# A change to a kernel

A Trainium2 kernel in raw Bass. Each change is traced through the code before it is run; then its result is given, and at the end why.

## The inputs

From the reference program:

~~~python
kernel_name = 'mk_adj_preln_d2_adj_r2_9f16a1'
~~~

The reference program's inputs, by name, type and shape:

~~~text
x: float32 [2048, 512]
adj: float32 [2048, 2048]
L0_gnn_W_seq: float32 [512, 512]
L0_gnn_a1: float32 [32]
L0_gnn_a2: float32 [32]
L0_gnn_W_out: float32 [512, 512]
L0_gnn_b_out: float32 [512]
L1_gnn_W_q: float32 [512, 512]
L1_gnn_b_q: float32 [512]
L1_gnn_W_k: float32 [512, 512]
L1_gnn_b_k: float32 [512]
L1_gnn_W_v: float32 [512, 512]
L1_gnn_b_v: float32 [512]
~~~

## The kernel

This version passes the check below. Parts that the changes do not touch are left out, as marked.

~~~python
from contextlib import ExitStack
import concourse.bass as bass
from concourse import mybir
ALU = mybir.AluOpType
ACT = mybir.ActivationFunctionType
AX_X = mybir.AxisListType.X
F32 = mybir.dt.float32
I32 = mybir.dt.int32
U32 = mybir.dt.uint32
BF16 = mybir.dt.bfloat16
P = 128
N = 2048
D = 512
T = N // P
C = D // P
H = 16
DH = D // H
# ... lines 18 to 28 left out
LONE_RANK = 13 * P + P // 2
ORDER = [11, 12, 13, 14, 15, 0, 6, 1, 7, 2, 8, 3, 9, 4, 10, 5]
SLOTS = [sum(n > t for n in SLOT_TILES) for t in ORDER]
FIRST_SLOT = [sum(SLOTS[:k]) for k in range(T + 1)]
NSLOT = FIRST_SLOT[T] - 4
EARLY = 12
RING = 20
FULL = 4 + 1
SEQ = [0, 1, 6, 8, 10, 5, 2, 7, 3, 9, 4, 11, 12, 13, 14, 15]
TURN = {t: k for k, t in enumerate(SEQ)}
AHEAD = {0: 0, 1: 1, 6: 2, 8: 4, 10: 6, 2: 8, 3: 9}
AHEAD_SLOTS = [(t, s) for t in AHEAD for s in range(SLOTS[t])]
LATE = {5: 0, 7: 8, 9: 13, 11: 17, 12: 0, 14: 2, 13: 4, 15: 8}
FREED_BY = {12: 5, 14: 5, 13: 5, 15: 7}
H1T_FREE = {2: 2, 3: 2, 4: 3, 5: 3, 6: 4, 7: 4, 8: 6, 9: 8}
GROUPS = [(6, 8, 10), (5,), (7,), (9,), (11,), (12, 14), (13, 15)]
# ... lines 45 to 51 stand in the diff
U_SEQ = [k for k in range(T) if k != NO_SLOT]
U_NO = {k: i for i, k in enumerate(U_SEQ)}
U_AT = {3: 0, 4: 1, 5: 2, 6: 3, 7: 4, 8: 5, 9: 6, 11: 7, 13: 8, 14: 9}
LONE0 = ORDER.index(LONE_RANK // P)
LONE = T - LONE_RANK // P
LN = N - LONE_RANK
PAD = LONE * P - LN
SIGNS = 12
DX = D + 1
HALF = D // 2 + 1
W2 = 2 * (DH + 1)
SHARED = max(2 * T * 3 * W2 + T * LONE * P, RING * SGR + 3 * D)
PAY = TOP + 2 + H
CAPS = [N + 1.0] + [float(P * SLOT_TILES[TOP - 1 - c]) for c in range(1, TOP)]
MASKS = 6 + TOP
LAG = 6
# ... lines 68 to 81 left out
def build(nc, x, adj, w_seq_d, a1_d, a2_d, w_out_d, b_out_d, wq_d, bq_d, wk_d, bk_d, wv_d, bv_d, out):
    ctx = ExitStack()
    with ctx:
        def sb(name, shape, dt=F32, stack=ctx):
            return stack.enter_context(nc.sbuf_tensor(name, shape, dt))
        def sem(name):
            return ctx.enter_context(nc.semaphore(name))
        psum = ctx.enter_context(nc.psum_tensor("psum", [P, 8, 512], F32))
        bank = [psum[:, i, :] for i in range(8)]
# ... lines 91 to 97 left out
        w_out = sb("w_out", [P, C, D])
# ... lines 99 to 118 left out
        hT = sb("hT", [P, 2, D])
# ... lines 120 to 123 left out
        x_loaded = [sem(f"x_loaded{b}") for b in range(XR)]
        adj_loaded = [sem(f"adj_loaded{b}") for b in range(AR)]
        wseq_loaded, a_loaded, wqk_loaded, wv_loaded, wout_loaded, vec_loaded = (
            sem(k) for k in "wseq_loaded a_loaded wqk_loaded wv_loaded wout_loaded vec_loaded".split())
        id_set, const_ready, masks_ready, before_set = (sem(k) for k in "id_set const_ready masks_ready before_set".split())
        warm_set, a_spread, a_set = (sem(k) for k in "warm_set a_spread a_set".split())
        wa_ready, a_ready, head_set, wt_tr, wt_copied, wa_mm, u_ready, hot_set, s1_set, s1_mm, s1_copied = (
            sem(k) for k in "wa_ready a_ready head_set wt_tr wt_copied wa_mm u_ready hot_set s1_set s1_mm s1_copied".split())
        var_ready, rstd_ready, ln_ready, h_done, tr_done, hT_done, mm_done, seq_copied = (
            sem(k) for k in "var_ready rstd_ready ln_ready h_done tr_done hT_done mm_done seq_copied".split())
        adj_squared, adj_searched, seq_stored = (sem(k) for k in "adj_squared adj_searched seq_stored".split())
        dve_step, act_step = sem("dve_step"), sem("act_step")
        hot_ready, count_mm, count_ready, place_mm, rank_ready, rec_stored, tab_loaded = (
            sem(k) for k in "hot_ready count_mm count_ready place_mm rank_ready rec_stored tab_loaded".split())
        max_tr, diag_ready, max_mm, bad_ready, bad_mm, shift_ready = (
            sem(k) for k in "max_tr diag_ready max_mm bad_ready bad_mm shift_ready".split())
        exp_done, rows_set, ub_ready = (sem(k) for k in "exp_done rows_set ub_ready".split())
        deg_ready, values_bad, lone_set, running, pool_step, sums_of = (
            sem(k) for k in "deg_ready values_bad lone_set running pool_step sums_of".split())
        rep_ready, qk_mm, qk_copied, wv_tr, wv_copied = (
            sem(k) for k in "rep_ready qk_mm qk_copied wv_tr wv_copied".split())
# ... lines 145 to 153 left out
        a_row = sb("a_row", [1, 2, DH], stack=first)
        own_dim = sb("own_dim", [P, DH], stack=first)
        a_own = sb("a_own", [P, 2, DH], stack=first)
# ... lines 157 to 173 left out
        before = sb("before", [P, P], stack=first)
# ... lines 175 to 194 left out
        with block:
            @block.sync
            def _(sp):
# ... lines 198 to 213 left out
                for t in range(1, T):
# ... lines 215 to 228 left out
                    if t == 11:
                        load_w(w_out, w_out_d, "(c p) n -> p c n", wout_loaded)
                sp.wait_ge(wout_loaded, 16)
            @block.gpsimd
            def _(pool):
# ... lines 234 to 242 left out
                pool.affine_select(out=own_head[:, :, :], in_=own_head[:, :, :], compare_op=ALU.is_ge, fill=0.0,
                                   base=0, pattern=[[P, C], [-DH, H]], channel_multiplier=1).then_inc(head_set, 1)
                pool.wait_ge(head_set, 2)
                pool.affine_select(out=own_head[:, :, :], in_=own_head[:, :, :], compare_op=ALU.is_ge, fill=0.0,
                                   base=DH - 1, pattern=[[-P, C], [DH, H]], channel_multiplier=-1).then_inc(head_set, 1)
# ... lines 248 to 259 left out
                def rows_of(i, b, w):
# ... lines 261 to 263 left out
                    step(pool.tensor_tensor(rest, b, high, ALU.subtract))
                    pool.tensor_copy(bias_rows[0:1, i, 0:w], high[0:1, :])
                    pool.tensor_copy(bias_rows[32:33, i, 0:w], rest_high[32:33, :])
                    step(pool.tensor_tensor(bias_rows[64:65, i, 0:w], rest[64:65, :], rest_high[64:65, :], ALU.subtract))
# ... lines 268 to 316 left out
                step(pool.tensor_tensor(s1_rest, s1, high, ALU.subtract))
                pool.tensor_copy(s1_parts[:, :, 1, :], rest_high)
                pool.tensor_tensor(s1_parts[:, :, 2, :], s1_rest, rest_high, ALU.subtract).then_inc(s1_set, 1)
# ... lines 320 to 325 left out
            def _(act):
# ... lines 327 to 340 left out
                def copy_hT(t):
# ... lines 342 to 344 left out
                    act.activation(hT[:, t % 2, :], bank[t % 2], ACT.Copy).then_inc(hT_done, 1)
                def copy_seq(t):
                    act.wait_ge(mm_done, t + 1)
                    act.activation(seq_all[:, t, :].rearrange("p (b n) -> p b n", b=2),
                                   psum[:, 2 + 2 * (t % 2):4 + 2 * (t % 2), 0:SX // 2], ACT.Copy).then_inc(seq_copied, 1)
                def copy_qk(i):
# ... lines 351 to 353 left out
                    act.activation(target[:, 0:HALF], bank[b][:, 0:HALF], ACT.Copy)
                    act.activation(target[:, HALF:DX], bank[b + 1][:, 0:DX - HALF], ACT.Copy).then_inc(qk_copied, 1)
                def copy_wv(m):
                    act.wait_ge(wv_tr, m + 1)
                    act.activation(wv_t[:, m, :], bank[4 + m], ACT.Copy).then_inc(wv_copied, 1)
# ... lines 359 to 367 left out
                for k in range(2):
                    last = act.activation(a_mat[:, :, k, :], own_head[:, :, :], ACT.Copy, scale=a_col[:, k:k + 1])
                last.then_inc(a_ready, 1)
                for m in range(C):
                    act.wait_ge(wt_tr, m + 1)
                    act.activation(w_t[:, m, :], bank[2 + m], ACT.Copy).then_inc(wt_copied, 1)
# ... lines 374 to 376 left out
                act.activation(w_seq[:, :, D:SX], bank[6][:, 0:C * 2 * H].rearrange("p (c n) -> p c n", c=C), ACT.Copy).then_inc(wa_ready, 1)
                for t in range(T):
# ... lines 379 to 382 left out
                    if t == 4:
                        act.wait_ge(before_set, 2)
                        act.activation(before_b[:, :], before[:, :], ACT.Copy).then_inc(u_ready, 1)
                    if t == 2:
                        act.wait_ge(vec_loaded, 2 * 16)
                        act.wait_ge(const_ready, 1)
                        for c in range(C):
                            act.activation(bq_rep[:, c, :], ones[:, :], ACT.Copy, scale=bq_col[:, c:c + 1])
                        act.activation(w_k[:, :, D], bk_col[:, :], ACT.Copy).then_inc(rep_ready, 1)
# ... lines 392 to 404 left out
                act.activation(s1t, bank[3][0:3 * H, 0:LN], ACT.Copy).then_inc(s1_copied, 1)
            @block.vector
            def _(dve):
# ... lines 408 to 431 left out
                step(dve.tensor_reduce(own_dim[:, :], ident[:, :].rearrange("p (q d) -> p d q", d=DH), AX_X, ALU.add))
# ... lines 433 to 435 left out
                step(dve.tensor_tensor(a_own[:, :, :], bank[7][:, 0:2 * DH].rearrange("p (k d) -> p k d", k=2),
                                       own_dim[:, :].unsqueeze(1).to_broadcast([P, 2, DH]), ALU.mult))
# ... lines 438 to 456 left out
                dve.tensor_tensor(hot[:, :, :], deg_c[:, :].unsqueeze(1).to_broadcast([P, TOP, T]),
# ... lines 458 to 485 left out
                dve.tensor_tensor(shift[:, :, :], seq_all[:, :, D:D + H], s2_max[:, :].unsqueeze(1).to_broadcast([P, T, H]),
                                  ALU.subtract).then_inc(shift_ready, 1)
# ... lines 488 to 491 left out
            def _(pe):
                def transposes(t):
                    pe.wait_ge(h_done, t + 1)
                    if t >= 2:
                        pe.wait_ge(hT_done, t - 1)
                    for c in range(C):
                        last = pe.transpose(bank[t % 2][:, c * P:(c + 1) * P], h_t[:, t % 2, c * P:(c + 1) * P], ident[:, :])
                    last.then_inc(tr_done, 1)
                def products(t):
# ... lines 501 to 503 left out
                    for c in range(C):
                        for i in range(2):
                            last = pe.matmul(bank[2 + 2 * (t % 2) + i][:, 0:SX // 2], hT[:, t % 2, c * P:(c + 1) * P],
# ... lines 507 to 513 left out
                pe.matmul(bank[7][:, 0:2 * DH], ones[0:1, :], a_row[:, :, :].rearrange("p k d -> p (k d)")).then_inc(a_spread, 1)
# ... lines 515 to 561 left out
                pe.matmul(bank[1][:, 0:P], count_b[:, :].to_broadcast([P, P]), before_b[:, :], start=False, stop=True).then_inc(place_mm, 1)
# ... lines 563 to 590 left out
def sparse_layers(nc, v):
    ctx = ExitStack()
    (x, out, psum, bank, ident, ones, seq_all, w_out, w_qk, wv_t, bias_rows, ones_b, bout_bc, bv_bc, u_bias_bc, h_t, hT, power, w_seq,
     tab, s2_max, bd, neg_s2, slot_no, seq_dram, h1_dram, record_dram, rank, pick, s1t,
     rec_stored, tab_loaded, seq_stored) = (v[k] for k in (
         "x out psum bank ident ones seq_all w_out w_qk wv_t bias_rows ones_b bout_bc bv_bc u_bias_bc h_t hT power w_seq "
         "tab s2_max bd neg_s2 slot_no seq_dram h1_dram record_dram rank pick s1t "
         "rec_stored tab_loaded seq_stored").split())
    with ctx:
        def sb(name, shape, dt=F32, stack=ctx):
            return stack.enter_context(nc.sbuf_tensor("s_" + name, shape, dt))
        def sem(name):
            return ctx.enter_context(nc.semaphore("s_" + name))
# ... lines 604 to 614 left out
        lone = sb("lone", [P, LONE, D])
# ... lines 616 to 620 left out
        a_fac = sb("a_fac", [P, LONE, H])
        c_fac = sb("c_fac", [P, LONE, H])
        x_got = sem("x_got")
        prep_step, fac_ready, fac_exp, tot_mm = (sem(k) for k in "prep_step fac_ready fac_exp tot_mm".split())
        bc_done, sign_done, twos_done, pad_set, r1_done, r2_done, mm_done, evac_done = (
            sem(k) for k in "bc_done sign_done twos_done pad_set r1_done r2_done mm_done evac_done".split())
# ... lines 627 to 633 left out
        split = [carve(T * 3 * W2).rearrange("p (t k w) -> p t k w", t=T, k=3) for _ in range(2)]
        ind = [carve(T * LONE * P // 2).bitcast(BF16).rearrange("p (t n) -> p t n", t=T) for _ in range(2)]
        assert at <= SHARED
        ev = x1[:, T // 2:T, :].rearrange("p t n -> p (t n)")[:, 0:H * LONE * W2].rearrange("p (h k w) -> p h k w", h=H, k=LONE)
        rec = sb("rec", [P, H, LONE, 1], stack=lone_ctx)
        at = 0
        late = carve(RING * SGR).rearrange("p (s n) -> p s n", n=SGR)
        spare = [carve(D) for _ in range(3)]
        assert at <= SHARED
        h_acc = spare[2]
        e = [bout_bc[:, :], u_bias_bc[:, 0:D]]
        early = sb("early", [P, EARLY, SGR], stack=lone_ctx)
        near_rank = sb("near_rank", [P, FIRST_SLOT[T]], U32, stack=lone_ctx)
        rank_stored = sem("rank_stored")
        sc = sb("sc", [P, NSLOT, H], stack=lone_ctx)
        top = sb("top", [P, T, H], stack=lone_ctx)
# ... lines 650 to 656 stand in the diff
            return max(H1T_FREE.get(k, 1) - 1, 0)
        u_all = seq_all
        def G(t):
            n = SLOTS[t]
            if t in AHEAD:
                return early[:, AHEAD[t]:AHEAD[t] + n, :]
            return late[:, LATE[t]:LATE[t] + n, :]
        def h1_no(t):
            return t + (t < NO_SLOT)
        def u_bank(t):
            return 6 if U_NO[t] % 2 else 4
        got = [sem(f"got_{t}") for t in range(T)]
        sc_ready, sc_exp, hid_ready, hid_tr, hidT_done, proj_done, elu_exp, x1_ready, var_ready, rstd_ready, ln_ready, h1_done = (
            sem(k) for k in "sc_ready sc_exp hid_ready hid_tr hidT_done proj_done elu_exp x1_ready var_ready rstd_ready ln_ready h1_done".split())
        h1_tr, h1T_done, u_done, u_copied, elu_in, summed, lone_done = (
            sem(k) for k in "h1_tr h1T_done u_done u_copied elu_in summed lone_done".split())
        h1_stored = [sem(f"h1_stored{i}") for i in range(2)]
        x_late = [sem(f"x_late{t}") for t in range(T - X_EARLY)]
        h_sum_mm = sem("h_sum_mm")
        z_ready, z_exp, agg_ready, a_tr, aT_done, o_done, o_added, dot_done, base_ready, sums_ready, weights_ready, none_set = (
            sem(k) for k in "z_ready z_exp agg_ready a_tr aT_done o_done o_added dot_done base_ready sums_ready weights_ready none_set".split())
        out_stored = sem("out_stored")
        z, zq, zp = (hT[:, 1, k * T * TOP:(k + 1) * T * TOP].rearrange("p (t s) -> p t s", t=T) for k in range(3))
        zc, zm, e0, den, z_t = (hT[:, 1, 3 * T * TOP + k * T:3 * T * TOP + (k + 1) * T] for k in range(5))
        none = sb("none", [P, 1], stack=lone_ctx)
# ... lines 682 to 692 stand in the diff
        with_slots = [sum(SLOTS[t] > 0 for t in SEQ1[:p]) for p in range(T + 1)]
        FLAT_ROWS = RING * SG // D
        ROWS_EARLY = FLAT_ROWS + C + LONE + 1
        ROWS_AGAIN = ROWS_EARLY + EARLY - 4
        def row(t, s):
            k = ROW1[t] + s
            if k >= ROWS_AGAIN:
                k -= ROWS_AGAIN
            if k < FLAT_ROWS:
                return shared[:, k * D:(k + 1) * D]
            if k < FLAT_ROWS + C:
                return w_out[:, k - FLAT_ROWS, :]
            if k < FLAT_ROWS + C + LONE:
                return lone[:, k - FLAT_ROWS - C, :]
            if k < ROWS_EARLY:
                return bv_bc[:, :]
            return early[:, 4 + k - ROWS_EARLY, 0:D]
        tot = [psum[:, 4 + 2 * k:6 + 2 * k, 0:H // 2 * (DH + 1)].rearrange("p b (h w) -> p b h w", h=H // 2) for k in range(2)]
        def acc(i):
            return psum[:, 2 * i:2 * i + 2, :].rearrange("p b (two w) -> p (b two) w", two=2)[:, 0:LONE, :]
# ... lines 713 to 715 left out
        with block:
            @block.vector
            def _(dve):
                step = chain(dve, prep_step)
                def split_two(n):
# ... lines 721 to 724 left out
                    step(dve.tensor_copy(w[:, :, :, DH], bd[:, :, :, n]))
                    step(dve.tensor_tensor(w[:, :, :, 0:DH], seq_all[:, :, n * DH:(n + 1) * DH].unsqueeze(2).to_broadcast([P, T, 2, DH]),
                                           bd[:, :, :, n].unsqueeze(3).to_broadcast([P, T, 2, DH]), ALU.mult))
                    dve.tensor_tensor(split[i][:, :, 1, :], split[i][:, :, 0, :], top_half(split[i][:, :, 0, :]),
                                      ALU.subtract).then_inc(r1_done, 1)
# ... lines 730 to 736 left out
                def evacuate(n):
                    i = n % 2
                    dve.wait_ge(mm_done, n + 1)
                    dve.tensor_reduce(ev[:, n, :, :], acc(i)[:, :, 0:3 * W2].rearrange("p b (k w) -> p b w k", k=3),
# ... lines 741 to 743 left out
                def tables():
                    dve.wait_ge(tab_loaded, 48)
                    step(dve.tensor_tensor(a_fac[:, :, :], s1_rank[:, LONE0:LONE0 + LONE, :],
                                           s2_max[:, :].unsqueeze(1).to_broadcast([P, LONE, H]), ALU.add))
                    step(dve.tensor_scalar(c_fac[:, :, :], a_fac[:, :, :], ALPHA - 1.0, 0.0, ALU.mult, ALU.min))
                    dve.tensor_scalar(a_fac[:, :, :], a_fac[:, :, :], 1.0 - ALPHA, 0.0, ALU.mult, ALU.min).then_inc(fac_ready, 1)
                    step(dve.tensor_tensor(valid[:, :, :], degree.unsqueeze(2).to_broadcast([P, T, TOP]),
                                           slot_no[:, :].unsqueeze(1).to_broadcast([P, T, TOP]), ALU.is_gt))
                    dve.tensor_scalar(pen[:, :, :], valid[:, :, :], 1.0, FAR, ALU.subtract, ALU.mult)
# ... lines 753 to 755 left out
                def group(g):
                    tiles = GROUPS[g]
                    K, n, o, p = SLOTS[tiles[0]], len(tiles), SCORE[tiles[0]], PLACE[tiles[0]]
                    seg = sc[:, o:o + n * K, :].rearrange("p (n k) h -> p n k h", k=K)
                    best = top[:, p:p + n, :]
                    return tiles, K, n, seg, best, best.unsqueeze(2).to_broadcast([P, n, K, H])
# ... lines 762 to 764 left out
                def scores(g):
                    tiles, K, n, seg, best, best_k = group(g)
                    for i, t in enumerate(tiles):
                        dve.wait_ge(got[t], 16 * K)
                        keep_ranks(t)
                        last = dve.tensor_tensor(seg[:, i, :, :], G(t)[:, :, D:SG], s1_rank[:, t:t + 1, :].to_broadcast([P, K, H]), ALU.add)
# ... lines 771 to 773 left out
                    step(dve.tensor_tensor(seg, seg, far.unsqueeze(3).to_broadcast([P, n, K, H]), ALU.add))
                    step(dve.tensor_reduce(best, seg.rearrange("p n k h -> p n h k"), AX_X, ALU.max))
                    dve.tensor_tensor(seg, seg, best_k, ALU.subtract).then_inc(sc_ready, 1)
# ... lines 777 to 782 left out
                def aggregate(k):
                    t = SEQ[k]
                    hb, K = hid[k % 4], SLOTS[t]
                    if k >= 4:
                        dve.wait_ge(hid_tr, k - 3)
# ... lines 788 to 798 left out
                    w = sc[:, o:o + K, :].unsqueeze(3).to_broadcast([P, K, H, DH])
# ... lines 800 to 815 left out
                    dve.wait_ge(x1_ready, t + 1)
                    step(dve.bn_stats(st6[:, b, :], x1[:, t, :]))
                    step(dve.bn_aggr(mv2[:, b, :], st6[:, b, :]))
                    if t >= 2:
                        dve.wait_ge(rstd_ready, t - 1)
                    dve.tensor_scalar(ve[:, b, :], mv2[:, b, 1:2], EPS, None, ALU.add).then_inc(var_ready, 1)
                def norm_bias(t):
                    b = t % 2
                    dve.wait_ge(rstd_ready, t + 1)
                    if t >= 2:
                        dve.wait_ge(h1_done, t - 1)
                    dve.scalar_tensor_tensor(nm[:, b, :], mv2[:, b, 0:1], -1.0, rs[:, b, :], ALU.mult, ALU.mult).then_inc(ln_ready, 1)
                def accumulate(t):
                    dve.wait_ge(h1_done, t + 1)
                    if t == 0:
                        dve.tensor_copy(h_acc[:, :], h_t[:, 0, :]).then_inc(summed, 1)
# ... lines 832 to 846 stand in the diff
                    dve.wait_ge(fac_exp, 1)
                    dve.wait_ge(lone_done, k + 1)
                    dve.tensor_tensor(up, up, a_fac[:, k, :].unsqueeze(2).to_broadcast(wide), ALU.mult)
                    step(dve.tensor_tensor(down, down, c_fac[:, k, :].unsqueeze(2).to_broadcast(wide), ALU.mult))
                    step(dve.tensor_tensor(up, up, down, ALU.add))
                    if k == 0:
                        step(dve.tensor_scalar(up[:, :, DH:DH + 1], up[:, :, DH:DH + 1], TINY, None, ALU.max))
                    step(dve.reciprocal(rec[:, :, k, :], up[:, :, DH:DH + 1]))
                    dve.tensor_tensor(lone[:, k, :].rearrange("p (h d) -> p h d", d=DH), up[:, :, 0:DH],
                                      rec[:, :, k, :].to_broadcast([P, H, DH]), ALU.mult).then_inc(lone_done, 1)
                    dve.wait_ge(lone_done, k + 2)
                for n in range(1, H):
                    split_two(n)
                    twos(n)
                    evacuate(n - 1)
                    if n == TABLES:
                        tables()
                scores(0)
                evacuate(H - 1)
                normalise(0)
                for t in SEQ[0:2]:
                    dve.wait_ge(got[t], 16)
                    keep_ranks(t)
                aggregate(2)
                aggregate(3)
                for k in range(1, T + 2):
                    if k - 1 < T:
                        residual(k - 1)
                    if 0 <= k - 2 < T:
# ... lines 876 to 881 stand in the diff
                        lone_rows(0)
                    if k == 6:
                        lone_rows(1)
                    if k in SCORES_AT:
# ... lines 886 to 893 stand in the diff
                def dot(t):
                    dve.wait_ge(got[t], 32 * SLOTS[t])
                    dve.wait_ge(u_copied, U_NO[TURN[t]] + 1)
                    for s in range(SLOTS[t]):
                        dots[0] += 1
                        if dots[0] > 2:
                            dve.wait_ge(dot_done, dots[0] - 2)
                        dve.tensor_tensor_reduce(junk[:, dots[0] % 2, :], u_all[:, t, 0:D], row(t, s), SCALE, 0.0,
                                                 ALU.mult, ALU.add, z[:, t, s:s + 1]).then_inc(dot_done, 1)
                def constants(lo, hi):
                    dve.wait_ge(u_copied, U_NO[max(TURN[t] for t in range(lo, hi) if TURN[t] != NO_SLOT)] + 1)
                    step(dve.tensor_scalar(zc[:, lo:hi], u_all[:, lo:hi, D], SCALE, None, ALU.mult))
                    step(dve.tensor_tensor(zp[:, lo:hi, :], pen[:, lo:hi, :], zc[:, lo:hi].unsqueeze(2).to_broadcast([P, hi - lo, TOP]), ALU.add))
                def bc(a, g):
                    return a[:, PARTS[g]].unsqueeze(2).to_broadcast([P, PART_TILES[g], TOP])
                def scores1(g):
                    part = PARTS[g]
                    zz, qq, m = z[:, part, :], zq[:, part, :], zm[:, part]
                    dve.wait_ge(dot_done, dots[0])
                    step(dve.tensor_tensor(zz, zz, zp[:, part, :], ALU.add))
# ... lines 914 to 917 left out
                    dve.tensor_tensor(zz, zz, bc(zm, g), ALU.subtract).then_inc(z_ready, 1)
                def normalise1(g):
                    part = PARTS[g]
                    zz, qq = z[:, part, :], zq[:, part, :]
                    d, e_, t_ = (a[:, part] for a in (den, e0, z_t))
                    dve.wait_ge(z_exp, g + 1)
                    dve.tensor_tensor(t_, e_, others[:, part], ALU.mult)
                    step(dve.tensor_reduce(d, zz, AX_X, ALU.add))
                    dve.tensor_tensor(qq, valid[:, part, :], bc(e0, g), ALU.mult)
# ... lines 927 to 929 left out
                    step(dve.tensor_tensor(zz, zz, qq, ALU.subtract))
# ... lines 931 to 995 left out
            def _(act):
# ... lines 997 to 1008 left out
                act.activation(c_fac[:, :, :], c_fac[:, :, :], ACT.Exp).then_inc(fac_exp, 1)
                def exp_scores(g):
                    tiles = GROUPS[g]
                    o = SCORE[tiles[0]]
                    seg = sc[:, o:o + len(tiles) * SLOTS[tiles[0]], :]
                    act.wait_ge(sc_ready, g + 1)
                    act.activation(seg, seg, ACT.Exp).then_inc(sc_exp, 1)
                exp_scores(0)
                def copy_u(t):
                    act.wait_ge(u_done, U_NO[t] + 1)
                    act.activation(u_all[:, SEQ[t], 0:HALF], bank[u_bank(t)][:, 0:HALF], ACT.Copy)
                    act.activation(u_all[:, SEQ[t], HALF:DX], bank[u_bank(t) + 1][:, 0:DX - HALF], ACT.Copy).then_inc(u_copied, 1)
                def copy_h1T(t):
                    act.wait_ge(h1_tr, h1_no(t))
                    if h1T_free(t):
                        act.wait_ge(hid_ready, h1T_free(t))
# ... lines 1025 to 1040 stand in the diff
                        if t >= 2:
                            act.wait_ge(h1_tr, h1_no(t - 2))
                            act.wait_ge(summed, t - 1)
                            act.wait_ge(h1_stored[t % 2], 16 * (t // 2))
                        act.activation(h_t[:, t % 2, :], x1[:, t, :], ACT.Relu, bias=nm[:, t % 2, :],
                                       scale=rs[:, t % 2, :]).then_inc(h1_done, 1)
                    if k < T:
                        act.wait_ge(proj_done, k + 1)
                        if k >= 2:
                            act.wait_ge(x1_ready, k - 1)
                        act.activation(e[k % 2], bank[2 + k % 2], ACT.Relu, scale=-1.0).then_inc(elu_in, 1)
                        act.wait_ge(elu_in, k + 1)
                        act.activation(e[k % 2], e[k % 2], ACT.Exp, scale=-1.0).then_inc(elu_exp, 1)
                    if k in SCORES_AT:
                        exp_scores(SCORES_AT[k])
                copy_u(11)
# ... lines 1057 to 1059 left out
                def base_of(p):
# ... lines 1061 to 1063 left out
                    if SLOTS[t]:
                        act.activation(hb[p % 4], h_sum, ACT.Copy, scale=e0[:, t:t + 1]).then_inc(base_ready, 1)
                    else:
                        act.activation(hb[p % 4], h_sum, ACT.Copy, scale=1.0 / N).then_inc(base_ready, 1)
                def exp_scores1(g):
                    part = PARTS[g]
                    act.wait_ge(z_ready, g + 1)
                    act.activation(z[:, part, :], z[:, part, :], ACT.Exp)
                    act.activation(e0[:, part], zm[:, part], ACT.Exp, bias=none[:, :], scale=-1.0).then_inc(z_exp, 1)
# ... lines 1073 to 1084 left out
                for k in range(T):
# ... lines 1086 to 1088 left out
                    act.activation(aT[k % 2], bank[k % 2], ACT.Copy).then_inc(aT_done, 1)
# ... lines 1090 to 1096 left out
            def _(sp):
                sp.dma_start(seq_dram.rearrange("(t p) c -> p t c", p=P)[:, :, SG:SGR], rank[:, :].bitcast(F32).unsqueeze(2),
# ... lines 1099 to 1109 left out
            def _(pool):
# ... lines 1111 to 1126 left out
                for n in range(H):
                    i = n % 2
                    pool.wait_ge(r1_done, n + 1)
                    pool.tensor_tensor(split[i][:, :, 2, :], split[i][:, :, 1, :], top_half(split[i][:, :, 1, :]),
                                       ALU.subtract).then_inc(r2_done, 1)
                    if n < T // 2:
                        scatter(2 * n, 2 * n + 2)
                    if n == AHEAD_FROM:
                        pool.wait_ge(tab_loaded, 48)
                        pool.wait_ge(seq_stored, T * 16)
                        pool.wait_ge(rank_stored, 16)
                    if n >= AHEAD_FROM:
                        for k in range(2 * (n - AHEAD_FROM), 2 * (n - AHEAD_FROM) + 2):
                            if k < len(AHEAD_SLOTS):
                                early_row(k)
                            elif k < len(AHEAD_SLOTS) + X_EARLY:
                                early_x(k - len(AHEAD_SLOTS))
                def gather(t, lo, hi):
                    if t in FREED_BY:
                        pool.wait_ge(hid_ready, TURN[FREED_BY[t]] - 1)
                    for s in range(lo, hi):
# ... lines 1148 to 1155 stand in the diff
                        pool.wait_ge(h1_done, t - 1)
                        pool.wait_ge(ln_ready, t - 1)
                    pool.tensor_tensor(rs[:, t % 2, :], ve[:, t % 2, :], power[:, :], ALU.pow).then_inc(rstd_ready, 1)
                    for part in GATHER.get(t, ()):
                        gather(*part)
                    for i in X_LATE.get(t, ()):
                        if i >= T // 2:
                            pool.wait_ge(lone_done, LONE + 1)
                        pool.indirect_dma_start(x1[:, i, :], None, x[:, :],
                                                bass.IndirectOffsetOnAxis(own[:, SEQ[i], :], 0)).then_inc(x_late[i - X_EARLY], 16)
# ... lines 1166 to 1171 stand in the diff
                            pool.wait_ge(agg_ready, 4)
                        pool.indirect_dma_start(row(t, s), None, h1_dram[:, :],
                                                bass.IndirectOffsetOnAxis(near_rank[:, FIRST_SLOT[t] + s:FIRST_SLOT[t] + s + 1], 0)).then_inc(got[t], 16)
                pool.wait_ge(hid_ready, T - 2)
                pool.wait_ge(summed, T)
                pool.wait_ge(proj_done, T)
                for i in range(2):
                    pool.wait_ge(h1_stored[i], T // 2 * 16)
                for t in SEQ1:
                    gather1(t)
                for p in range(T):
                    t = SEQ1[p]
                    pool.wait_ge(o_added, p + 1)
                    pool.indirect_dma_start(out[:, :], bass.IndirectOffsetOnAxis(own[:, t, :], 0),
                                            x1[:, TURN[t], :], None).then_inc(out_stored, 16)
                pool.wait_ge(out_stored, T * 16)
            @block.tensor
            def _(pe):
                def broadcast(n):
                    for b in (4, 6):
                        last = pe.matmul(bank[b + n % 2][:, 0:LN], pick[:, n:n + 1].to_broadcast([3 * H, P]), s1t)
# ... lines 1193 to 1198 left out
                for n in range(H):
# ... lines 1200 to 1203 left out
                    for j in range(T):
# ... lines 1205 to 1211 left out
                        for k in range(LONE):
                            last = pe.matmul(acc(i)[:, k, 0:3 * W2], ind[i][:, j, k * P:(k + 1) * P],
                                             rhs.rearrange("p t w -> p (t w)"), start=(j == 0 and k != 1), stop=(j == T - 1 and k != 0))
                    last.then_inc(mm_done, 1)
                def transposes(k):
                    if k < 2:
                        pe.wait_ge(got[k], 16)
                    else:
                        pe.wait_ge(hid_ready, k - 1)
                    if k:
                        pe.wait_ge(hidT_done, k)
                    rows = early[:, k, 0:D] if k < 2 else hid[k % 4]
                    for c in range(C):
                        last = pe.transpose(bank[0][:, c * P:(c + 1) * P], rows[:, c * P:(c + 1) * P], ident[:, :])
                    last.then_inc(hid_tr, 1)
                def project(k):
                    pe.wait_ge(hidT_done, k + 1)
                    if k >= 2:
# ... lines 1230 to 1236 stand in the diff
                    pe.wait_ge(h1_done, t + 1)
                    if t:
                        pe.wait_ge(h1T_done, h1_no(t) - 1)
                    for c in range(C):
                        last = pe.transpose(bank[1][:, c * P:(c + 1) * P], h_t[:, t % 2, c * P:(c + 1) * P], ident[:, :])
                    last.then_inc(h1_tr, 1)
                def queries(t):
                    pe.wait_ge(h1T_done, h1_no(t))
                    pe.wait_ge(lone_done, 1)
                    used = [U_NO[i] for i in U_SEQ if i < t and u_bank(i) == u_bank(t)]
                    if used:
                        pe.wait_ge(u_copied, used[-1] + 1)
                    for i, (lo, hi) in enumerate(((0, HALF), (HALF, DX))):
                        pe.matmul(bank[u_bank(t) + i][:, 0:hi - lo], ones_b[:, :], bias_rows[:, 1, lo:hi], start=True, stop=False)
                    for c in range(C):
                        for i, (lo, hi) in enumerate(((0, HALF), (HALF, DX))):
                            last = pe.matmul(bank[u_bank(t) + i][:, 0:hi - lo], h1T(t)[:, c * P:(c + 1) * P], w_qk[:, c, lo:hi],
# ... lines 1254 to 1261 stand in the diff
                            for b in range(2):
# ... lines 1263 to 1273 stand in the diff
                pe.wait_ge(summed, T)
                pe.wait_ge(hidT_done, T)
                pe.matmul(bank[0], ones[:, 0:P], h_acc).then_inc(h_sum_mm, 1)
                for t in range(EARLY, T):
                    queries(t)
                def transposes1(k):
                    if SLOTS[SEQ1[k]]:
                        pe.wait_ge(agg_ready, with_slots[k + 1])
                    else:
                        pe.wait_ge(base_ready, k + 1)
                    if k >= 2:
                        pe.wait_ge(aT_done, k - 1)
                    if k == 1:
                        pe.wait_ge(h1T_done, T - 1)
                    for c in range(C):
                        last = pe.transpose(bank[k % 2][:, c * P:(c + 1) * P], hb[k % 4][:, c * P:(c + 1) * P], ident[:, :])
                    last.then_inc(a_tr, 1)
                def products(t):
# ... lines 1292 to 1299 left out
                    for c in range(C):
                        last = pe.matmul(bank[2 + t % 4], aT[t % 2][:, c * P:(c + 1) * P], wv_t[:, c, :],
# ... lines 1302 to 1314 left out
def dense_layers(nc, v):
    ctx = ExitStack()
    (x, adj, out, bank, ident, ones, seq_all, w_out, w_qk, wv_t, bout_bc, bv_bc, u_bias_bc, s2t_dram,
     h_t, hT) = (v[k] for k in (
        "x adj out bank ident ones seq_all w_out w_qk wv_t bout_bc bv_bc u_bias_bc s2t_dram h_t hT").split())
    with ctx:
        def sb(name, shape, dt=F32):
            return ctx.enter_context(nc.sbuf_tensor(name, shape, dt))
        def sem(name):
            return ctx.enter_context(nc.semaphore("dense_" + name))
# ... lines 1325 to 1341 left out
        ub_tr = sem("ub_tr")
        s2_tr, s2_copied, s2_stored = sem("s2_tr"), sem("s2_copied"), sem("s2_stored")
        adj_loaded, x_loaded, s2_loaded = sem("adj_loaded"), sem("x_loaded"), sem("s2_loaded")
        pen_ready, score_ready, exp_done, tr_done, eT_done, pv_done, head_done = (
            sem(s) for s in "pen_ready score_ready exp_done tr_done eT_done pv_done head_done".split())
        hidT_tr, hidT_done, proj_done, y_ready, elu_exp, ln_ready, h1_done, h1_tr, h1T_done, x1_stored, x1_ready = (
            sem(s) for s in "hidT_tr hidT_done proj_done y_ready elu_exp ln_ready h1_done h1_tr h1T_done x1_stored x1_ready".split())
        dve_step = sem("dve_step")
        var_ready, rstd_ready = sem("var_ready"), sem("rstd_ready")
        tail_step, l1_step, out_stored = sem("tail_step"), sem("l1_step"), sem("out_stored")
        adj2_loaded, x2_loaded = sem("adj2_loaded"), sem("x2_loaded")
        u_done, u_copied, z_done, z_ready, p_done, p_tr, pT_done, agg_done, agg_ready, aT_tr, aT_done, o_done, o_ready = (
            sem(s) for s in "u_done u_copied z_done z_ready p_done p_tr pT_done agg_done agg_ready aT_tr aT_done o_done o_ready".split())
# ... lines 1355 to 1381 left out
        with block:
# ... lines 1383 to 1401 left out
            def dve_tail(dve, t):
                at = t * 6
                dve.wait_ge(proj_done, t + 1)
# ... lines 1405 to 1425 left out
            def _(dve):
                with dve.Fori(0, T) as t:
                    dve.wait_ge(adj_loaded, t * 16 + 16)
                    dve.tensor_scalar(adj_t[:, :], adj_t[:, :], 1.0, MASK, ALU.subtract, ALU.mult).then_inc(pen_ready, 1)
                    dve.wait_ge(pen_ready, t + 1)
                    dve.memset(v["gate"][:, :], 0.0)
                    with dve.Fori(0, H) as h:
# ... lines 1433 to 1450 left out
                        dve.tensor_scalar(hid[:, bass.ds(h * DH, DH)], bank[2][:, 0:DH], small[:, 2:3], None, ALU.mult).then_inc(head_done, 1)
# ... lines 1452 to 1454 left out
            def _(act):
                with act.Fori(0, T) as t:
# ... lines 1457 to 1461 left out
                    act.activation(hT[:, 0, :], bank[3][:, :], ACT.Copy).then_inc(hidT_done, 1)
# ... lines 1463 to 1467 left out
                    act.activation(h1T[:, :, bass.ds(t * P, P)],
                                   bank[5][:, :].rearrange("p (c n) -> p c n", c=C), ACT.Copy).then_inc(h1T_done, 1)
            @block.tensor
            def _(pe):
                pe.transpose(bank[2][:, 0:P], ident[:, :], ident[:, :]).then_inc(pv_done, 1)
                with pe.Fori(0, T) as t:
                    with pe.Fori(0, H) as h:
# ... lines 1475 to 1484 left out
                        for j in range(T):
                            last = pe.matmul(bank[2][:, 0:DH], eT[:, j * P:(j + 1) * P],
                                             seq_all[:, j, :][:, bass.ds(h * DH, DH)], start=(j == 0), stop=(j == T - 1))
# ... lines 1488 to 1492 left out
                    pe.wait_ge(hidT_done, t + 1)
                    for c in range(C):
                        last = pe.matmul(bank[4][:, :], hT[:, 0, c * P:(c + 1) * P], w_out[:, c, :],
                                         start=(c == 0), stop=(c == C - 1))
                    last.then_inc(proj_done, 1)
# ... lines 1498 to 1503 left out
        with block:
# ... lines 1505 to 1547 left out
            def _(act):
                with act.Fori(0, T) as t:
# ... lines 1550 to 1556 left out
                    act.activation(hT[:, 0, :], bank[5][:, :], ACT.Copy).then_inc(aT_done, 1)
            @block.tensor
            def _(pe):
                with pe.Fori(0, T) as t:
# ... lines 1561 to 1590 left out
                    for c in range(C):
                        last = pe.matmul(bank[6][:, :], hT[:, 0, c * P:(c + 1) * P], wv_t[:, c, :],
# ... lines 1593 to 1612 left out
~~~

## The check

Each version is built for the chip and then run in the instruction-level simulator with its race detector on. The run must end, and the outputs must be finite and agree with the reference within bounds. A version can fail by a data race, a semaphore race, a deadlock, NaN or inf, wrong values, a read of memory that it has not written, or a refusal by the build. The simulator fills memory that was never written with NaN and refuses most reads of bytes that still belong to an earlier tile. The race detector takes semaphore waits and drains, with what follows from them, as order. Queue order serves between TensorE's matmuls and transposes, except in the row-tile case below; on another engine it does not order a compute instruction's write after an earlier compute instruction's read, whatever the distance. It also counts as data races, when nothing orders them, two engines on one PSUM bank and 32-partition quadrant, reads included; two matmuls from different row tiles of one tiling mode into one bank and quadrant; and two Pool instructions in which different Q7 cores both read or both write the same 16 partitions, the cores being counted from each operand's start partition. A wait on an engine's compute instruction covers its earlier compute instructions. Most reads of SBUF or PSUM bytes last written under another tensor's name are refused, padding included.

## Change 1, to the kernel above

~~~diff
--- before.py
+++ after.py
@@ -45,7 +45,7 @@
 SCORES_AT = {2: 1, 4: 2, 6: 3, 8: 4, 9: 5, 10: 6}
 PLACE = {t: p for p, t in enumerate(t for g in GROUPS for t in g)}
 SCORE = {t: sum(SLOTS[i] for i in PLACE if PLACE[i] < PLACE[t]) for t in PLACE}
-GATHER = {0: ((7, 1, 4),), 1: ((7, 4, 5), (9, 0, 2)), 2: ((9, 2, 4), (11, 0, 1)), 3: ((11, 1, 3),),
+GATHER = {0: ((5, 6, 8), (7, 0, 2)), 1: ((7, 2, 5),), 2: ((9, 0, 3),), 3: ((9, 3, 4), (11, 0, 2)), 4: ((11, 2, 3),),
           5: ((12, 0, 2),), 6: ((14, 0, 2),), 7: ((13, 0, 3),), 8: ((15, 0, 3),)}
 X_LATE = {0: (4,), 1: (5,), 2: (6,), 3: (7,), 6: (8, 9), 7: (10, 11), 8: (12, 13), 9: (14,), 10: (15,)}
 NO_SLOT = TURN[4]
@@ -650,7 +650,7 @@
         st6, mv2, ve, rs, nm = (sb(k, [P, 2, w], stack=lone_ctx) for k, w in (("st6", 6), ("mv2", 2), ("ve", 1), ("rs", 1), ("nm", 1)))
         flat = w_seq[:, :, :].rearrange("p c n -> p (c n)")
         hid = [flat[:, H * W2:H * W2 + D], flat[:, H * W2 + D:H * W2 + 2 * D], spare[0], spare[1]]
-        hidT = hT[:, 0, :]
+        hidT = [hT[:, 0, :], hT[:, 1, :]]
         def h1T(t):
             return early[:, t % EARLY, 0:D]
         def h1T_free(k):
@@ -682,11 +682,13 @@
         h_sum = w_seq[:, 0, 0:D]
         junk = w_seq[:, 1:3, 0:D]
         hb = [h_t[:, 0, :], h_t[:, 1, :], spare[0], spare[1]]
-        aT = [hidT, e[0]]
+        aT = [hidT[0], e[0]]
         TABLES = 10
         AHEAD_FROM = 9
         WARM_3 = 8
         NONE = -10000.0
+        BREAK_FROM = 4
+        idle = sc[:, 0:20, :]
         PARTS = [slice(0, 4), slice(6, T, 2), slice(11, T, 2), slice(5, 10, 2)]
         PART_TILES = [len(range(T)[part]) for part in PARTS]
         FIRSTS = (5, 10, 13)
@@ -832,15 +834,15 @@
                     else:
                         dve.wait_ge(summed, t)
                         dve.tensor_tensor(h_acc[:, :], h_acc[:, :], h_t[:, t % 2, :], ALU.add).then_inc(summed, 1)
-                def lone_totals():
+                def lone_totals(b):
                     dve.wait_ge(tot_mm, 1)
-                    for b in range(2):
-                        part = ev[:, b * H // 2:(b + 1) * H // 2, :, :]
-                        up, down = part[:, :, :, 0:DH + 1], part[:, :, :, DH + 1:W2]
-                        sums = [tot[i][:, b, :, :].unsqueeze(2).to_broadcast([P, H // 2, LONE, DH + 1]) for i in range(2)]
-                        dve.tensor_tensor(up, up, sums[0], ALU.add)
-                        last = dve.tensor_tensor(down, sums[1], down, ALU.subtract)
-                    last.then_inc(lone_done, 1)
+                    part = ev[:, b * H // 2:(b + 1) * H // 2, :, :]
+                    up, down = part[:, :, :, 0:DH + 1], part[:, :, :, DH + 1:W2]
+                    sums = [tot[i][:, b, :, :].unsqueeze(2).to_broadcast([P, H // 2, LONE, DH + 1]) for i in range(2)]
+                    dve.tensor_tensor(up, up, sums[0], ALU.add)
+                    last = dve.tensor_tensor(down, sums[1], down, ALU.subtract)
+                    if b:
+                        last.then_inc(lone_done, 1)
                 def lone_rows(k):
                     wide = [P, H, DH + 1]
                     up, down = ev[:, :, k, 0:DH + 1], ev[:, :, k, DH + 1:W2]
@@ -876,6 +878,8 @@
                         accumulate(k - 2)
                     if k - 1 in SCORES_AT:
                         normalise(SCORES_AT[k - 1])
+                    if k <= 2:
+                        lone_totals(k - 1)
                     if k - 1 < T:
                         norm_bias(k - 1)
                     if k == 4:
@@ -886,8 +890,6 @@
                         scores(SCORES_AT[k])
                     if k >= 2 and k + 2 < T:
                         aggregate(k + 2)
-                    if k == 2:
-                        lone_totals()
                     if k == 6:
                         lone_rows(2)
                 dots = [0]
@@ -1025,16 +1027,19 @@
                     if t >= EARLY:
                         act.wait_ge(u_done, t - EARLY + 1)
                     act.activation(h1T(t), bank[1], ACT.Copy).then_inc(h1T_done, 1)
+                def copy_hidT(k):
+                    act.wait_ge(hid_tr, k + 1)
+                    if k >= 2:
+                        act.wait_ge(proj_done, k - 1)
+                    act.activation(hidT[k % 2], bank[0], ACT.Copy).then_inc(hidT_done, 1)
+                copy_hidT(0)
                 for k in range(T + 1):
-                    if k < T:
-                        act.wait_ge(hid_tr, k + 1)
-                        if k:
-                            act.wait_ge(proj_done, k)
-                        act.activation(hidT, bank[0], ACT.Copy).then_inc(hidT_done, 1)
                     if k in U_AT:
                         copy_u(U_AT[k])
                     if k >= 2 and k - 2 != NO_SLOT:
                         copy_h1T(k - 2)
+                    if k + 1 < T:
+                        copy_hidT(k + 1)
                     if k >= 1:
                         t = k - 1
                         act.wait_ge(ln_ready, t + 1)
@@ -1148,8 +1153,7 @@
                         pool.indirect_dma_start(G(t)[:, s, :], None, seq_dram[:, :],
                                                 bass.IndirectOffsetOnAxis(tab[:, t, s:s + 1], 0)).then_inc(got[t], 16)
                 pool.wait_ge(mm_done, H)
-                gather(5, 0, 8)
-                gather(7, 0, 1)
+                gather(5, 0, 6)
                 for t in range(T):
                     pool.wait_ge(var_ready, t + 1)
                     if t >= 2:
@@ -1166,6 +1170,8 @@
                 def gather1(t):
                     for s in range(SLOTS[t]):
                         k = ROW1[t] + s
+                        if k >= BREAK_FROM:
+                            pool.memset(idle, 0.0)
                         if k == ROWS_EARLY:
                             pool.wait_ge(u_done, U_NO[EARLY - 1] + 1)
                         if k == ROWS_AGAIN:
@@ -1230,7 +1236,7 @@
                         pe.wait_ge(x1_ready, k - 1)
                     pe.matmul(bank[2 + k % 2], ones_b[:, :], bias_rows[:, 0, 0:D], start=True, stop=False)
                     for c in range(C):
-                        last = pe.matmul(bank[2 + k % 2], hidT[:, c * P:(c + 1) * P], w_out[:, c, :],
+                        last = pe.matmul(bank[2 + k % 2], hidT[k % 2][:, c * P:(c + 1) * P], w_out[:, c, :],
                                          start=False, stop=(c == C - 1))
                     last.then_inc(proj_done, 1)
                 def transposes_h1(t):
@@ -1254,8 +1260,15 @@
                                              start=False, stop=(c == C - 1))
                     last.then_inc(u_done, 1)
                 pe.wait_ge(evac_done, H - 1)
+                transposes(0)
                 for k in range(T):
-                    transposes(k)
+                    if k in U_AT:
+                        queries(U_AT[k])
+                    if k >= 2 and k - 2 != NO_SLOT:
+                        transposes_h1(k - 2)
+                    if k + 1 < T:
+                        transposes(k + 1)
+                    project(k)
                     if k == 0:
                         pe.wait_ge(evac_done, H)
                         for i in range(2):
@@ -1263,11 +1276,6 @@
                                 last = pe.matmul(bank[4 + 2 * i + b][:, 0:H // 2 * (DH + 1)], ident[:, i:i + 1].to_broadcast([P, P]),
                                                  ev[:, b * H // 2:(b + 1) * H // 2, 0, i * (DH + 1):(i + 1) * (DH + 1)])
                         last.then_inc(tot_mm, 1)
-                    if k in U_AT:
-                        queries(U_AT[k])
-                    if k >= 2 and k - 2 != NO_SLOT:
-                        transposes_h1(k - 2)
-                    project(k)
                 transposes_h1(T - 2)
                 queries(11)
                 transposes_h1(T - 1)
~~~

### Trace

1. The hunks, in the diff's order.
- `GATHER`: tile 5 is split 0-6 and 6-8, and tiles 7, 9 and 11 are re-spread. It touches the `late` slots and `got`.
- `hidT` becomes two buffers, `hT[:, 0, :]` and `hT[:, 1, :]`.
- `aT` uses `hidT[0]`; new `BREAK_FROM = 4` and `idle = sc[:, 0:20, :]`.
- `lone_totals(b)` is split in halves. Half 0 runs at DVE k=1 and half 1 at k=2, both before `norm_bias`; the old call after `aggregate` goes.
- ACT: `copy_hidT(k)` runs one turn ahead, and its wait on `proj_done` is relaxed to k-1.
- Pool: first `gather(5, 0, 6)`, and a `memset(idle)` before rows with k >= 4 in `gather1`.
- PE: `project` reads `hidT[k % 2]`. `transposes(0)` stands before the loop and `transposes(k + 1)` before `project(k)`. At k=0 the block with `pe.wait_ge(evac_done, H)` and the `tot` matmuls now follows `project(0)`.

2. Gathers. Tile 5 gets 6 slots up front, then 6-8 at t=0, so 8 in all. Tile 7 gets 0-2 and 2-5, so 5. Tile 9 gets 0-3 and 3-4, so 4. Tile 11 gets 0-2 and 2-3, so 3. These match the old totals and the `LATE` spans 0-8, 8-13, 13-17, 17-20.
Can a score wait on a gather that waits on it? `scores(1)` at DVE k=2 needs tile 5 complete; Pool issues its last slots at t=0 after `var_ready` 1, which `residual(0)` gives at DVE k=1. Tile 11 completes at t=4 on `var_ready` 5, given at DVE k=5, and group 4 is scored at k=8. Tile 9 completes at t=3, before k=6. No cycle.

3. `hidT` double buffer. `copy_hidT(k)` for k >= 2 waits `proj_done` >= k-1, which is `project(k-2)`, the previous reader of buffer k%2. For k=2 that is `project(0)`; for k=15, `project(13)`. Bank 0 is rewritten by `transposes(k)` only after `hidT_done` >= k, which means `copy_hidT(k-1)` has read it. `project(k)` waits `hidT_done` >= k+1. All three hold.
The scratch `z`, `zq`, `zp` lies in `hT[:, 1, ...]`, which `project(15)` now reads. `dot` waits on `got[t]` from `gather1`, and Pool first waits `proj_done` T. That order covers `dot`'s writes to `z`; for `zp` and `zc`, ACT's last exp waits `proj_done` 16, and the lines by which `residual(15)` waits on it are left out.

4. Turn order across engines. `transposes(k+1)` needs `hid_ready` k, given by `aggregate(k+1)` at DVE turn k-1. That turn needs `residual(k-2)`, hence `project(k-2)`, and `h1_done` k-2 from ACT turn k-2. With k=4: `transposes(5)` needs `aggregate(5)` in DVE turn 3, after `normalise(1)`, whose exp stands in ACT turn 2. With k=14: `transposes(15)` needs `aggregate(15)` in DVE turn 13. Each of these dependences points to an earlier turn, so they show no deadlock.

5. `lone_totals` halves. Half 0 at DVE k=1 waits `tot_mm` 1, issued on PE at k=0 after `project(0)`, which `residual(0)` needs in any case. The reads are of banks 4 to 7. The first `queries` stands at k=3 and waits `lone_done` 1, which the last instruction of half 1 raises; a wait on it covers the earlier ones. `lone_rows(0)` at k=4 waits the same value. Those banks stay ordered.

6. The moved block at k=0. The last accumulators are for n = H-1 = 15, so i = 1 and `acc(1)` is `psum[:, 2:4, :]`, banks 2 and 3. `evacuate(15)` is the DVE `tensor_reduce(ev[:, n, :, :], acc(i)...)` that reads them; `evac_done` H stands for its end.
PE's new order is: `pe.wait_ge(evac_done, H - 1)`, `transposes(0)` into bank 0, `transposes(1)` into bank 0, `project(0)`, and only then `pe.wait_ge(evac_done, H)`. The value H-1 frees banks 0 and 1 (n=14), so both transposes are safe. `project(0)`, however, begins with a matmul into `bank[2 + k % 2]`, which is bank 2, start=True. Formerly the wait for H stood ahead of it.

7. Does another wait order `project(0)` after `evacuate(15)`? Its only wait is `hidT_done` >= 1, since the `x1_ready` wait is for k >= 2. `hidT_done` 1 is `copy_hidT(0)` on ACT, which waits `hid_tr` 1 from `transposes(0)`; that waits `got[0]`, an early gather, and H-1 evacuations.
ACT passes `exp_scores(0)` first, which waits `sc_ready` 1 from `scores(0)`. On DVE `scores(0)` stands just before `evacuate(H - 1)`, so `sc_ready` proves nothing about the evacuation. `transposes(1)` waits `got[1]` and `hidT_done` 1. The first DVE signal after `evacuate(15)` that PE takes through `hid_ready` is for `transposes(2)`, at k=1. No chain closes it.
So a TensorE write to bank 2 and a VectorE read of bank 2, on the same quadrants, are unordered. The Trainium skill's PSUM page says a TensorE write racing a VectorE read on one bank and quadrant is not arbitrated and raises an error. If the matmul wins, the last head's sums would be lost as well.

8. Remaining place: the Pool memsets. `idle` lies in `sc`, last read in `aggregate(15)`; Pool waits `hid_ready` T-2 = 14, which `aggregate(15)` raises, before `gather1`. An SBUF memset is legal on Pool, and each repeat starts at partition 0, so each Q7 core rewrites its own 16 partitions. Nothing reads the zeros.

9. Weighing. The gathers, the double buffer and the turn order hold on the printed lines. The one fault is `project(0)` ahead of `wait_ge(evac_done, H)`. The missing order exists on every schedule, and a detector that takes only waits and drains, with what follows from them, as order should report it whether or not the values suffer. Wrong values would rank behind it. The forecast is a data race on PSUM bank 2 between PE's `project(0)` and DVE's `evacuate(15)`.

Verdict before the run: it fails with a data race (chance of passing: 4 in 100).

### Result

The version failed with a data race.

~~~text
PsumBankConflict: PSUM bank conflict (core 0): PE WRITE(psum) and the earlier DVE READ(psum) both use PSUM bank 2, partitions 0-31, and nothing orders them: the earlier instruction is DVE instruction #280 and engine PE is only synchronized with DVE instructions through #279.
Prior Instruction I-1502 : DVE TensorReduce wait:S[s_mm_done]>=16 out=[dt.float32@s_x1_set+7066:[[8192, 128], [1, 198]]] in=[dt.float32@psum_set+1024:[[4096, 128], [256, 3], [1, 66], [66, 3]]] op=AluOpType.add axis=AxisListType.X  update:S[s_evac_done]++1
Current Instruction I-4529 :  PE Matmult wait:S[s_hidT_done]>=1 out=[dt.float32@psum_set+1024:[[4096, 128], [1, 512]]] in=[dt.bfloat16@bias_rows_set:[[1539, 128], [1, 512]], dt.bfloat16@ones_b_set:[[128, 128], [1, 128]]] start_tensor_calc=True stop_tensor_calc=False tile_size=(128, 128) tile_position=(0, 0) 
~~~

## Trying a fix

Steps 6 and 7 found this fault. I-4529 is the opening matmul of `project(0)` into bank 2, its only wait `s_hidT_done` >= 1; I-1502, DVE #280, is `evacuate(15)`, covered only through #279. The `evac_done` H wait must precede `project(0)`.

~~~diff
--- before.py
+++ after.py
@@ -1269,7 +1269,8 @@
                     if k + 1 < T:
                         transposes(k + 1)
+                    if k == 0:
+                        pe.wait_ge(evac_done, H)
                     project(k)
                     if k == 0:
-                        pe.wait_ge(evac_done, H)
                         for i in range(2):
                             for b in range(2):
~~~

The wait for 16 evacuations now stands ahead of the first write to banks 2 and 3, and still ahead of the `tot` matmuls. `evacuate(15)` needs only `mm_done` 16 and the DVE work before it, nothing from `project(0)`, so no cycle arises. Both early transposes stay ahead of the wait. What remains is a second fault in left-out lines, such as an order on `hT[:, 1, :]` or `sc`; the printed waits make that unlikely. Chance of passing: 88 in 100.

The patched version failed with a data race.

~~~text
RaceCondition: Single-core race (core 0)
WRITE(s_sc) without proper synchronization with prior op WRITE(s_sc) which is Pool instruction #202, but this WRITE is only synchronized with Pool instructions through #197.
Prior Instruction I-3400 :  PL Memset out=[dt.float32@s_sc_set:[[576, 128], [1, 320]]] mode=Const constant=0 
Current Instruction I-3404 :  PL Memset out=[dt.float32@s_sc_set:[[576, 128], [1, 320]]] mode=Const constant=0 
~~~

### A second try, on top of the first

The PSUM conflict is gone, so the first cause and patch stand; another fault that it hid now shows. I-3400 and I-3404 are two runs of `pool.memset(idle, 0.0)` in `gather1`. Both write the same 320 elements per partition of `s_sc`, which is `sc[:, 0:20, :]` with `H` = 16. The earlier is Pool #202, and the later is ordered only after Pool through #197. Change 1 repeats the memset for every row from `BREAK_FROM` on, with no semaphore between two runs; queue order on Pool does not serve here, although step 8 relied on each core rewriting its own partitions. A repair can make each memset wait for the one before. A private semaphore does so for every pair, while 576 elements per partition cannot give each memset its own 320.

~~~diff
--- before.py
+++ after.py
@@ -674,4 +674,5 @@
         x_late = [sem(f"x_late{t}") for t in range(T - X_EARLY)]
         h_sum_mm = sem("h_sum_mm")
+        idle_done = sem("idle_done")
         z_ready, z_exp, agg_ready, a_tr, aT_done, o_done, o_added, dot_done, base_ready, sums_ready, weights_ready, none_set = (
             sem(k) for k in "z_ready z_exp agg_ready a_tr aT_done o_done o_added dot_done base_ready sums_ready weights_ready none_set".split())
@@ -1168,9 +1169,13 @@
                         pool.indirect_dma_start(x1[:, i, :], None, x[:, :],
                                                 bass.IndirectOffsetOnAxis(own[:, SEQ[i], :], 0)).then_inc(x_late[i - X_EARLY], 16)
+                breaks = [0]
                 def gather1(t):
                     for s in range(SLOTS[t]):
                         k = ROW1[t] + s
                         if k >= BREAK_FROM:
-                            pool.memset(idle, 0.0)
+                            if breaks[0]:
+                                pool.wait_ge(idle_done, breaks[0])
+                            pool.memset(idle, 0.0).then_inc(idle_done, 1)
+                            breaks[0] += 1
                         if k == ROWS_EARLY:
                             pool.wait_ge(u_done, U_NO[EARLY - 1] + 1)
~~~

Each memset raises `idle_done` by one, and the next waits for the count reached so far, so every pair of writes to `idle` is ordered. Each wait is met by an earlier instruction of the same queue, so it cannot deadlock. The first memset passed the detector already. One semaphore more must fit, and code that the run had not reached, such as the use of `hT[:, 1, :]` for `z`, may still hold a fault; both risks look small. Chance of passing: 86 in 100.

The patched version passed the check.

The passing run confirms both waits on this path; it was not run on a chip. Moving `evac_done` H cures the PSUM fault and gives up the overlap of `project(0)` with `evacuate(15)`. `idle_done` truly orders the memsets, though no printed line reads their zeros. The first try's "second fault in left-out lines" was wrong: the fault stood in the printed `gather1`. No run tested the memset hunk alone.

## Why change 1 failed

The rule for the first fault is the checker's and the Trainium skill's PSUM page: TensorE and VectorE may not touch one bank and 32-partition quadrant unordered. Before the change, `pe.wait_ge(evac_done, H)` stood in the `k == 0` block ahead of `project(k)` and kept banks 2 and 3 safe.

The rule for the second is the checker's alone, as the run shows it: two Pool writes of the same bytes need a wait or a drain that orders them, and place in the queue is not taken as that order.

For the first fault a chip is exposed too. The PSUM page says such a collision is not arbitrated, raises `PSUM_COLLISION` and gives wrong reads. An early matmul would also overwrite those of the last head's sums that lie in bank 2. Whether the two meet in time on a chip was not run. For the second, each memset writes the same zeros and no printed line reads them, so no wrong value follows from the printed lines.

The trace in hindsight. Steps 6 and 7 decided the first fault and hold: the moved wait, and the chain from `hidT_done` that stops short of the evacuation.

Step 8 fell short. It took the repeated Pool memsets as safe because each core rewrites its own partitions, and asked for no wait between them; the second run reported just that pair. So step 9 is false where it counts one fault: the first one hid another.

Step 3 left one point resting on left-out lines, the order of `zp` and `zc` after `project(15)`. The patched version keeps those lines and passes the check. The turn order of step 4 and the gathers of step 2 are unchanged there too.

To carry over. When a matmul block that begins with a semaphore wait is moved later on the TensorE queue, list what now runs ahead of that wait, and check each newly exposed PSUM write against the earlier reads and writes of its bank and quadrant by other engines. When an instruction is repeated on one scratch area, check its repeats against each other as well.
